# A change to a kernel

A Trainium2 kernel in raw Bass. Each change is traced through the code before it is run; then its result is given, and at the end why.

## The inputs

The reference program's inputs, by name, type and shape:

~~~text
x: float32 [2, 256, 64, 64]
L0_conv_gn_gamma: float32 [256]
L0_conv_gn_beta: float32 [256]
L0_conv_w_qkv: float32 [768, 256]
L0_conv_w_proj: float32 [256, 256]
L0_conv_b_proj: float32 [256]
L1_conv_W: float32 [256, 4]
L1_conv_b: float32 [256]
L2_conv_w1: float32 [64, 256]
L2_conv_bn1_g: float32 [64]
L2_conv_bn1_b: float32 [64]
L2_conv_bn1_m: float32 [64]
L2_conv_bn1_v: float32 [64]
L2_conv_woff: float32 [27, 64, 3, 3]
L2_conv_boff: float32 [27]
L2_conv_w2: float32 [64, 64, 3, 3]
L2_conv_dcn_b: float32 [64]
L2_conv_bn2_g: float32 [64]
L2_conv_bn2_b: float32 [64]
L2_conv_bn2_m: float32 [64]
L2_conv_bn2_v: float32 [64]
L2_conv_w3: float32 [256, 64]
L2_conv_bn3_g: float32 [256]
L2_conv_bn3_b: float32 [256]
L2_conv_bn3_m: float32 [256]
L2_conv_bn3_v: float32 [256]
L3_conv_gn1_g: float32 [256]
L3_conv_gn1_b: float32 [256]
L3_conv_dw1: float32 [256, 1, 7, 7]
L3_conv_pw1: float32 [18, 256, 1, 1]
L3_conv_pwb1: float32 [18]
L3_conv_w1: float32 [256, 256, 3, 3]
L3_conv_b1: float32 [256]
L3_conv_gn2_g: float32 [256]
L3_conv_gn2_b: float32 [256]
L3_conv_dw2: float32 [256, 1, 7, 7]
L3_conv_pw2: float32 [18, 256, 1, 1]
L3_conv_pwb2: float32 [18]
L3_conv_w2: float32 [256, 256, 3, 3]
L3_conv_b2: float32 [256]
~~~

## The kernel

This version passes the check below. Parts that the changes do not touch are left out, as marked.

~~~python
from contextlib import ExitStack
import numpy as np
import concourse.bass as bass
from concourse import mybir
F32, F16, I32 = mybir.dt.float32, mybir.dt.float16, mybir.dt.int32
ALU = mybir.AluOpType
ACT = mybir.ActivationFunctionType
AX = mybir.AxisListType
B, C, H, W = 2, 256, 64, 64
PIX = H * W
CH = C // 128
NT = PIX // 128
NHEAD, D = 4, 64
CB = 64
EPS = 1e-5
CHUNK = 512
NCH = PIX // CHUNK
TY = H + 2
KK = 9
ROWS2, ROWS7 = H + 2, H + 6
O2, O3 = 27, 18
# ... lines 22 to 24 left out
QB = PIX // CHUNK
# ... lines 26 to 29 left out
GN0_G, GN0_B, BN3_G, BN3_B, BN3_M, BN3_V, GN1_G, GN1_B, B1, GN2_G, GN2_B, B2 = range(12)
BN1_G, BN1_B, BN1_M, BN1_V, DCN_B, BN2_G, BN2_B, BN2_M, BN2_V = range(9)
def program(nc, x, wqkv, wproj, pos_l, pos_r, vec, vec64, w1, woff, boff, w2, w3, dw, pw, pwb, wd,
            ident, mean32, mean8, sel2, sel3, base2, base3, out):
    ctx = ExitStack()
    with ctx:
        def sb(name, shape, dt=F32):
            return ctx.enter_context(nc.sbuf_tensor(name, shape, dt))
        def sem(name):
            return ctx.enter_context(nc.semaphore(name))
        table64 = [nc.dram_tensor(f"corners64_{b}", (TY * TY, 4 * CB), F32, kind="Internal").ap() for b in range(B)]
        table256 = [nc.dram_tensor(f"corners256_{b}", (TY * TY, 4 * C), F32, kind="Internal").ap() for b in range(B)]
        between = nc.dram_tensor("between", (128, CH, PIX), F32, kind="Internal").ap()
        resid = [nc.dram_tensor(f"resid{b}", (128, CH, PIX), F32, kind="Internal").ap() for b in range(B)]
        img1 = sb("img1", [128, CH, ROWS7 * W])
        X = img1[:, :, 3 * W:3 * W + PIX]
        wqkv_s = sb("wqkv_s", [128, CH, 3 * C])
        wproj_s = sb("wproj_s", [128, CH, C])
        pos_r_s = sb("pos_r_s", [38, C])
        vec_s = sb("vec_s", [128, 12, CH])
# ... lines 50 to 60 left out
        sel3_s = sb("sel3_s", [7 * O3, 7 + O3])
# ... lines 62 to 82 left out
            def f32(self, *dims, parts=128, dt=F32):
                n = int(np.prod(dims))
                words = n if dt != F16 else n // 2
                view = arena[0:parts, self.at:self.at + words]
                self.at += words
                assert self.at <= ARENA, self.at
                if dt != F32:
                    view = view.bitcast(dt)
                if len(dims) > 1:
                    names = "abcd"[:len(dims)]
                    view = view.rearrange(f"p ({' '.join(names)}) -> p {' '.join(names)}",
                                          **dict(zip(names, dims)))
                return view
# ... lines 96 to 105 left out
        RC = att.f32(CHUNK)
# ... lines 107 to 110 left out
        POSL = [att.f32(2, C, parts=38) for _ in range(2)]
        img0 = Carver().f32(CH, ROWS7 * W)
        IMG = [img0, img1]
        INNER = [im[:, :, 3 * W:3 * W + PIX] for im in IMG]
        side_at = CH * ROWS7 * W
        bot = Carver(side_at)
        HP2 = bot.f32(ROWS2 * W, parts=CB)
        TS2 = [bot.f32(4, CB)]
        T2 = [bot.f32(CHUNK, parts=3 * O2)]
        BASE2 = bot.f32(NT, O2)
        OFF2 = bot.f32(NT, O2)
        NS2 = bot.f32(CHUNK, parts=CB)
        TAPS = NCH * KK
# ... lines 124 to 130 stand in the diff
        TS3 = off.f32(4, C)
        FR3 = shared.f32(NT, O3)
        FL3 = shared.f32(NT, O3)
        W4_3 = off.f32((TAPS + 1) * 16)
        IDX3 = off.f32((TAPS + 3) * 4, dt=I32)
        local_at = max(bot.at, off.at)
# ... lines 137 to 145 left out
        H2 = [one.f32(128, parts=CB) for _ in range(2)]
        TS2.append(passing.f32(4, CB))
        T2.append(passing.f32(CHUNK, parts=3 * O2))
        MASK2 = passing.f32(NT, KK)
        FR2 = passing.f32(NT, O3)
        FL2 = passing.f32(NT, O3)
        CO2 = passing.f32(NT, O3)
        two = Carver(local_at)
        WD = two.f32(KK, CH, C)
        WS3 = two.f32(3, 16)
        IS3 = two.f32(3, 4, dt=I32)
        SAMP = [two.f32(4, C) for _ in range(3)]
# ... lines 158 to 163 stand in the diff
        dve_step = sem("dve_step")
        act_step = sem("act_step")
        pool_step = sem("pool_step")
# ... lines 167 to 195 left out
        x_back = sem("x_back")
        rectified = sem("rectified")
        borders = sem("borders")
# ... lines 199 to 204 stand in the diff
        tp_free = sem("tp_free")
        ts_ready = sem("ts_ready")
        ts_free0 = sem("ts_free0")
        ts_free1 = sem("ts_free1")
        t_ps = sem("t_ps")
        t_ready = sem("t_ready")
        off_ready = sem("off_ready")
# ... lines 212 to 221 left out
        e_free = sem("e_free")
        chain = sem("chain")
        st_ps = sem("st_ps")
        st_ready = sem("st_ready")
        prod_ready = sem("prod_ready")
# ... lines 227 to 232 stand in the diff
        wd_loaded = sem("wd_loaded")
        arrived = sem("arrived")
        go_act = sem("go_act")
# ... lines 236 to 245 left out
        def chunk(n):
            return bass.ds(n * CHUNK, CHUNK)
        units = [("k", 0, c) for c in range(QB)] + [("q", 0, c) for c in range(QB)]
        units += [("qk"[i % 2], 1, i // 2) for i in range(2 * QB)] + [("v", 0, j) for j in range(NT // 2)]
        first = list(range(QB + 2))
# ... lines 251 to 273 left out
        def _(sp):
# ... lines 275 to 303 left out
            for tab, cc in ((table64[0], CB), (table64[1], CB), (table256[0], C), (table256[1], C)):
                rows = tab.rearrange("(y x) c -> y x c", y=TY)
                for yy in (0, H, H + 1):
                    sp.dma_start(tab.rearrange("(y x) c -> y (x c)", y=TY)[yy, :].rearrange("(p f) -> p f", p=128),
                                     ZERO[:, 0:TY * 4 * cc // 128]).then_inc(borders, 16)
                for xx in (0, W, W + 1):
                    sp.dma_start(rows[1:H, xx, :], ZERO[0:H - 1, 0:4 * cc]).then_inc(borders, 16)
                n_borders += 6
            def table_writes(p, n, stage, table, cc):
                sp.wait_ge(ts_ready, 1)
                sp.sem_inc(ts_ready, -1)
                rows = table.rearrange("(y x) (k c) -> y x k c", y=TY, k=4)
                for dy in range(2):
                    for dx in range(2):
                        for r in range(2):
                            dst = rows[bass.ds(8 * n + r + 1 - dy, 4, 2), 1 - dx:1 - dx + W, 2 * dy + dx, :]
                            sp.dma_start(dst.rearrange("y x c -> x y c"),
                                             stage[r * W:(r + 1) * W, :, :]).then_inc(ts_free[p], 16)
# ... lines 322 to 379 left out
            for i in range(4):
                at = slice(i * PIX // 4, (i + 1) * PIX // 4)
                sp.dma_start(INNER[0][:, :, at], between[:, :, at]).then_inc(x_back, 16)
            meet()
            go()
            with sp.Fori(0, NCH // 2) as n2:
                for p in range(2):
                    table_writes(p, 2 * n2 + p, TS2[p], table64[1], CB)
# ... lines 388 to 395 left out
            def keep_residual(b, n):
                sp.wait_ge(rectified, CH * (n + 1))
                sp.dma_start(resid[b][:, :, chunk(n)], INNER[b][:, :, chunk(n)]).then_inc(spilled[0], 16)
            def tables_and_residuals(b, stage, table, cc):
# ... lines 400 to 417 stand in the diff
            go()
            tables_and_residuals(1, TS2[0], table64[0], CB)
            meet()
# ... lines 421 to 427 left out
            tables_and_residuals(0, TS3, table256[1], C)
            meet()
            sp.sem_inc(rectified, -CH * NCH)
            sp.sem_inc(weighted, -NT)
            sp.sem_inc(summed_up, -NT)
            go()
# ... lines 434 to 441 stand in the diff
            sp.sem_inc(evicted, -CH * NCH)
            go()
# ... lines 444 to 451 stand in the diff
            sp.sem_inc(evicted, -CH * NCH)
            go()
            sp.dma_start(WD, wd[1]).then_inc(wd_loaded, 16)
            fetch_residual(1)
            meet()
            go()
# ... lines 458 to 469 stand in the diff
            fetch_residual(0)
            meet()
            go()
            with sp.Fori(0, NCH) as g:
                group_done(0, g)
# ... lines 475 to 480 stand in the diff
        @block.gpsimd
        def _(pool):
            pool.memset(w2_s[:, 4, :], 0.0).then_inc(pool_step, 1)
            pool.wait_ge(pool_step, 1)
            pool.sem_inc(pool_step, -1)
            pool.memset(minus_half[:, :], -0.5).then_inc(pool_step, 1)
            pool.wait_ge(pool_step, 1)
            pool.sem_inc(pool_step, -1)
            pool.memset(ZERO, 0.0).then_inc(pool_step, 1)
            pool.wait_ge(pool_step, 1)
            pool.sem_inc(pool_step, -1)
# ... lines 492 to 502 left out
            for b in range(B):
                inverse_root(grs[:, :])
                for what, value in ((COEF, 0.0), (MSTAT, 0.0), (ONES, 1.0)):
                    pool.memset(what, value).then_inc(pool_step, 1)
                pool.wait_ge(pool_step, 3)
                pool.sem_inc(pool_step, -3)
                for h in range(2):
                    pool.memset(COEF[64 * h:64 * h + 1, :], ROW_COEF).then_inc(pool_step, 1)
                pool.wait_ge(pool_step, 2)
                pool.sem_inc(pool_step, -2)
# ... lines 513 to 530 left out
                for n in range(STEPS):
# ... lines 532 to 535 left out
                    if kc == 1:
                        pool.tensor_tensor(SUMS[u % 2][:, 0, :], P[(n - 1) % 4][:, 0, :], P[n % 4][:, 0, :],
                                           ALU.add).then_inc(sum_a, 2)
                    elif kc > 1:
                        pool.wait_ge(sum_a, n)
                        pool.tensor_tensor(SUMS[u % 2][:, 0, :], SUMS[u % 2][:, 0, :], P[n % 4][:, 0, :],
                                           ALU.add).then_inc(sum_a, 1)
# ... lines 543 to 554 left out
            for at in (0, (H + 1) * W):
                pool.memset(HP2[:, at:at + W], 0.0).then_inc(pool_step, 1)
            for at in (0, (H + 3) * W):
                for im in IMG:
                    pool.memset(im[:, :, at:at + 3 * W], 0.0).then_inc(pool_step, 1)
            pool.memset(IDX2[:, NT:NT + 4, :], 0).then_inc(pool_step, 1)
            pool.wait_ge(pool_step, 7)
            pool.sem_inc(pool_step, -7)
# ... lines 563 to 574 left out
            def gathers256(b):
                with pool.Fori(0, TAPS // 3) as i:
                    for k in range(3):
                        pool.wait_ge(is_ready, 1)
                        pool.sem_inc(is_ready, -1)
                        for t in range(4):
# ... lines 581 to 583 left out
                            pool.indirect_dma_start(
                                G3[4 * k + t].rearrange("p a c -> p (a c)"), None, table256[b],
# ... lines 586 to 588 left out
            meet()
            meet()
# ... lines 591 to 596 stand in the diff
            meet()
            pool.memset(IDX3[:, TAPS * 4:], 0).then_inc(pool_step, 1)
            pool.memset(W4_3[:, TAPS * 16:], 0.0).then_inc(pool_step, 1)
            pool.wait_ge(pool_step, 2)
            pool.sem_inc(pool_step, -2)
# ... lines 602 to 617 left out
        def _(pe):
            mm, tr = nc.tensor.matmul, nc.tensor.transpose
# ... lines 620 to 755 left out
            def offset_conv(table, img, halves, ksize, wts, tbuf, no, sel):
                ko = ksize * no
                def rows(blk, p):
                    first = True
                    for half in range(halves):
                        for ky in range(ksize):
                            last = mm(ps[0:ko, 2 + p, :], wts(half, ky), img(half)[:, bass.ds((8 * blk + ky) * W, CHUNK)],
                                      start=first, stop=(half == halves - 1 and ky == ksize - 1))
                            first = False
                    last.then_inc(t_ps, 1)
                def shifted(p):
                    pe.wait_ge(t_ready, 1)
                    pe.sem_inc(t_ready, -1)
# ... lines 769 to 773 left out
                    last.then_inc(off_ready, 1)
# ... lines 775 to 791 left out
            def table2(n, p):
# ... lines 793 to 796 left out
                for t in range(4):
                    last = tr(ps[:, 1, t * CB:(t + 1) * CB], HP2[:, bass.ds((8 * n + 1) * W + t * 128, 128)],
# ... lines 799 to 804 left out
            def side_shifted(tbuf, ksize, no, sel):
                pe.wait_ge(side_bank, 1)
                pe.sem_inc(side_bank, -1)
                for t in range(4):
# ... lines 809 to 814 stand in the diff
            def side_conv1(n):
                pe.wait_ge(side_bank, 1)
                pe.sem_inc(side_bank, -1)
                for half in range(CH):
                    last = mm(ps[0:CB, 5, :], w1_s[:, half, :], INNER[0][:, half, chunk(n)],
                              start=(half == 0), stop=(half == CH - 1))
                last.then_inc(h1_ready, 1)
            def side_table2():
                pe.wait_ge(stage_ready, 1)
                pe.sem_inc(stage_ready, -1)
                pe.wait_ge(side_bank, 1)
                pe.sem_inc(side_bank, -1)
# ... lines 827 to 829 left out
            def side_rows2(n):
                for ky in range(3):
                    last = mm(ps[0:3 * O2, 4, :], woff_s[:, ky, :], HP2[:, bass.ds((8 * n + ky) * W, CHUNK)],
                              start=(ky == 0), stop=(ky == 2))
                last.then_inc(t_ps, 1)
            def side_table3(part):
# ... lines 836 to 838 left out
                pe.wait_ge(side_bank, 1)
                pe.sem_inc(side_bank, -1)
# ... lines 841 to 846 left out
            def side_rows3(b, n, some):
                for i in some:
                    half, ky = i // 7, i % 7
                    last = mm(ps[0:7 * O3, 4, :], WO[:, half, ky, :], IMG[b][:, half, bass.ds((8 * n + ky) * W, CHUNK)],
                              start=(i == 0), stop=(i == 13))
                    if i == 13:
                        last.then_inc(t_ps, 1)
            def products64(side):
# ... lines 855 to 870 left out
                def mixed(p):
                    for i in range(5):
                        rows = 128 if i < 4 else CB
                        last = mm(ps[0:CB, 2, 0:128], w2_s[0:rows, i, :], SMT2[p][0:rows, i, :],
# ... lines 875 to 878 left out
                    pe.wait_ge(e_free, 1)
                    pe.sem_inc(e_free, -1)
                    for oh in range(CH):
                        last = mm(ps[:, 3, oh * 128:(oh + 1) * 128], w3_s[:, oh * 128:(oh + 1) * 128],
                                  H2[p], start=True, stop=True)
                    last.then_inc(e_ready, 1)
                def beside(n, q, first, ahead, last):
                    if side == 64:
                        if q == 0 and not last:
# ... lines 888 to 894 stand in the diff
                            side_rows2(n)
# ... lines 896 to 906 stand in the diff
                        if not (last and q == 3):
                            summed(4 * n + q + 1, (q + 1) % 4)
                        else:
                            staged_sums()
                        mixed(q % 2)
                if side == 64:
# ... lines 913 to 918 left out
                summed(0, 0, begins=True)
                four(0, first=True)
                with pe.Fori(1, NCH - 2) as n:
                    four(n)
                four(NCH - 2, ahead=False)
                four(NCH - 1, ahead=False, last=True)
                side_shifts_done()
# ... lines 926 to 932 stand in the diff
                        if t % 2 == 0:
                            pe.wait_ge(half_done, 2 * tap + t // 2 + 1 + NG // 2)
# ... lines 935 to 938 left out
                def tap(g, k):
                    if k == 0:
                        pe.wait_ge(evicted, CH * g + CH)
                    for oh in range(CH):
                        for half in range(CH):
                            last = mm(ps[:, 6 + oh, :],
                                      WD[:, k, half, oh * 128:(oh + 1) * 128], ST[k % 3][:, half, :],
                                      start=(k == 0 and half == 0), stop=(k == KK - 1 and half == CH - 1))
                        if k == KK - 1:
                            last.then_inc(o_ready, 1)
                    if k < KK - 1:
                        last.then_inc(st_free, 1)
# ... lines 951 to 954 left out
                        transposes(KK * g + k + 1, (k + 1) % 3)
                    tap(g, k)
# ... lines 957 to 968 stand in the diff
                            beside(g, k, first, last)
                        staged_tap(g, k, last and k == KK - 1)
                if side is not None:
# ... lines 972 to 977 left out
                nine(0, first=True)
                with pe.Fori(1, NCH - 1) as g:
                    nine(g)
# ... lines 981 to 987 stand in the diff
            meet()
            gn_means(mean8_s)
# ... lines 990 to 1008 left out
        def _(act):
            af = nc.scalar.activation
# ... lines 1011 to 1013 left out
            for b in range(B):
                act.wait_ge(scalar_in, 1)
                act.sem_inc(scalar_in, -1)
                af(X[:, 1, :], X[:, 1, :], ACT.Identity, scale=gsc[:, 1:2], bias=gbi[:, 1:2]).then_inc(act_step, 1)
# ... lines 1018 to 1026 left out
                def sums_copy(u):
# ... lines 1028 to 1030 left out
                    af(RC, ps[:, 7, :], ACT.Copy).then_inc(aux_done, 1)
# ... lines 1032 to 1040 left out
                def raw_output(u):
# ... lines 1042 to 1044 left out
                    af(ORAW[u % 2], ps[:, 6, :], ACT.Copy).then_inc(o_done, 1)
                def unit_copy(i):
# ... lines 1047 to 1052 left out
                    af(to, ps[:, i % 4, :], ACT.Copy).then_inc(unit_copied, 1)
# ... lines 1054 to 1079 left out
            for n in range(NCH):
# ... lines 1081 to 1083 left out
                af(HP2[:, (8 * n + 1) * W:(8 * n + 9) * W], ps[half, 0, :], ACT.Relu, scale=bnf1[half, 0:1],
                   bias=bnf1[half, 1:2]).then_inc(stage_ready, 1)
            def side_hidden(n):
# ... lines 1087 to 1089 left out
                af(HP2[:, bass.ds((8 * n + 1) * W, CHUNK)], ps[0:CB, 5, :], ACT.Relu, scale=bnf1[0:CB, 0:1],
                   bias=bnf1[0:CB, 1:2]).then_inc(side_copied, 1)
                act.wait_ge(side_copied, 1)
                act.sem_inc(side_copied, -1)
                act.sem_inc(side_bank, 1)
                act.sem_inc(stage_ready, 1)
            def side_normal(b, n, half):
                at = chunk(n)
                af(NS3[:, half, :], INNER[b][:, half, at], ACT.Relu,
                   scale=gsc[:, half:half + 1], bias=gbi[:, half:half + 1])
                af(INNER[b][:, half, at], INNER[b][:, half, at], ACT.Relu,
                   scale=gsc[:, half:half + 1], bias=gbi[:, half:half + 1]).then_inc(stage_ready, 1)
            def side_copy(to, width, begins, ends):
                act.wait_ge(side_ps, 1)
                act.sem_inc(side_ps, -1)
                if begins:
                    act.wait_ge(ts_free0, 16 * 8)
                    act.sem_inc(ts_free0, -16 * 8)
                af(to.rearrange("p a b -> p (a b)"), ps[:, 5, 0:width], ACT.Copy).then_inc(side_copied, 1)
                act.wait_ge(side_copied, 1)
                act.sem_inc(side_copied, -1)
                act.sem_inc(side_bank, 1)
                if ends:
                    act.sem_inc(ts_ready, 1)
            def side_copy2():
# ... lines 1115 to 1120 stand in the diff
                    act.wait_ge(summed_up, t + NG2 + 1)
                    af(SMT2[p][:, 0:4, :].rearrange("p a b -> p (a b)"), ps[:, 6 * p, :],
                       ACT.Copy).then_inc(smt_ready, 1)
                    af(SMT2[p][0:CB, 4, :], ps[0:CB, 1, 0:128], ACT.Copy).then_inc(smt_ready, 1)
                    af(IS2[:, q, :], IDX2[:, bass.ds(t + 4, 1), :].rearrange("p a k -> p (a k)"), ACT.Copy).then_inc(is_ready, 1)
                def activated(p):
# ... lines 1127 to 1149 stand in the diff
                    side_copy2()
                    side_hidden(1)
                else:
                    for half in range(CH):
                        side_normal(1, 0, half)
                    for part in range(2):
                        side_copy3(part)
# ... lines 1157 to 1163 stand in the diff
                four(NCH - 1, ahead=False, last=True)
            def copies256(b, turn, layer, side):
                def weights(j, k):
                    af(WS3[:, k, :], W4_3[:, bass.ds(j * 16, 16)], ACT.Copy).then_inc(act_step, 1)
                def products(i, k):
                    act.wait_ge(act_step, 1)
                    act.sem_inc(act_step, -1)
                    for h in range(2):
# ... lines 1172 to 1174 left out
                        for t in (2 * h, 2 * h + 1):
                            af(ps[:, h, (t % 2) * C:(t % 2 + 1) * C], G3[4 * k + t][:, 0, :], ACT.Copy,
                                   scale=WS3[:, k, 4 * t:4 * t + 1]).then_inc(prod_ready, 1)
                    weights(3 * i + k + 1, (k + 1) % 3)
                    af(IS3[:, k, :], IDX3[:, bass.ds((3 * i + k + 3) * 4, 4)], ACT.Copy).then_inc(is_ready, 1)
                def staged(k):
                    act.wait_ge(st_ps, 1)
                    act.sem_inc(st_ps, -1)
                    act.wait_ge(st_free, 1)
# ... lines 1184 to 1211 stand in the diff
                    for half in range(CH):
                        side_normal(side, 0, half)
                    for part in range(2):
                        side_copy3(part)
# ... lines 1216 to 1228 stand in the diff
            af(MASK2, OFF2[:, :, O3:O2], ACT.Sigmoid).then_inc(mask_ready, 1)
            meet()
            copies64(64)
            meet()
            af(MASK2, OFF2[:, :, O3:O2], ACT.Sigmoid).then_inc(mask_ready, 1)
# ... lines 1234 to 1249 left out
        def _(dve):
            v = nc.vector
            dve.sem_inc(aol_free, 2)
            dve.sem_inc(side_bank, 1)
# ... lines 1254 to 1257 left out
            dve.sem_inc(e_free, 1)
# ... lines 1259 to 1261 left out
            dve.sem_inc(st_free, 3)
            dve.sem_inc(evicted, CH)
# ... lines 1264 to 1266 left out
            def fold(sc, bi, g, bb, m, var, extra=None):
                v.tensor_scalar(sc, var, EPS, None, ALU.add).then_inc(dve_step, 1)
# ... lines 1269 to 1283 left out
                else:
# ... lines 1285 to 1290 left out
                    v.tensor_tensor(bi, bi, bb, ALU.add).then_inc(dve_step, 1)
# ... lines 1292 to 1299 left out
            def group_stats(src, parts):
                for c in range(8):
                    if c % 2 == 0:
                        dve.wait_ge(parts[c // 2], 16)
                        dve.sem_inc(parts[c // 2], -16)
# ... lines 1305 to 1309 left out
            def group_norm(gamma, beta):
# ... lines 1311 to 1318 left out
                v.tensor_tensor(mv[:, :, 1], mv[:, :, 1], gsq[:, :], ALU.add).then_inc(dve_step, 1)
# ... lines 1320 to 1333 left out
                v.tensor_scalar(grs[:, :], gvar[:, :], EPS, None, ALU.add).then_inc(dve_step, 1)
# ... lines 1335 to 1339 left out
                v.tensor_tensor(gsc[:, :], grs[:, :], vec_s[:, gamma, :], ALU.mult).then_inc(dve_step, 1)
# ... lines 1341 to 1345 left out
                v.tensor_tensor(gbi[:, :], vec_s[:, beta, :], gtm[:, :], ALU.subtract).then_inc(dve_step, 1)
                dve.wait_ge(dve_step, 1)
                dve.sem_inc(dve_step, -1)
            def table_and_offsets(stage, pv, off, base, ksize, tbuf, sel, no):
# ... lines 1350 to 1359 left out
                def block(blk, p):
                    dve.wait_ge(t_ps, 1)
                    dve.sem_inc(t_ps, -1)
# ... lines 1363 to 1367 left out
                    for i, kx in enumerate(others):
# ... lines 1369 to 1371 left out
                        v.scalar_tensor_tensor(rows[:, :, to], moved[:, :, at], sel[:, kx:kx + 1], rows[:, :, to],
                                               op0=ALU.mult, op1=ALU.add).then_inc(
# ... lines 1374 to 1376 left out
                    dve.wait_ge(off_ready, 1)
                    dve.sem_inc(off_ready, -1)
                    v.tensor_tensor(off.rearrange("p a b -> p (a b)")[:, at], ps[:, 6 + p, 0:4 * no],
                                        base.rearrange("p a b -> p (a b)")[:, at], ALU.add).then_inc(off_free, 1)
# ... lines 1381 to 1388 left out
            def corners(off, co, fr, fl, w4, idx, sorted_by, mask=None):
                v.tensor_scalar(co, off[:, :, 0:O3], 0.0, float(H + 1), ALU.max, ALU.min).then_inc(dve_step, 1)
# ... lines 1391 to 1411 left out
                v.scalar_tensor_tensor(co[:, :, 0:KK], fl2[:, :, :, 0], float(TY), fl2[:, :, :, 1],
                                            op0=ALU.mult, op1=ALU.add).then_inc(dve_step, 1)
# ... lines 1414 to 1418 left out
                v.tensor_scalar(co, fr, -1.0, 1.0, ALU.mult, ALU.add).then_inc(dve_step, 1)
# ... lines 1420 to 1440 left out
            for b in range(B):
# ... lines 1442 to 1444 left out
                v.tensor_scalar(X[:, 0, :], X[:, 0, :], gsc[:, 0:1], gbi[:, 0:1], ALU.mult, ALU.add).then_inc(dve_step, 1)
# ... lines 1446 to 1468 left out
                def add_b(n):
# ... lines 1470 to 1475 left out
                    if kc == 1:
                        v.tensor_tensor(SUMS[u % 2][:, 1, :], P[(n - 1) % 4][:, 1, :], P[n % 4][:, 1, :],
                                        ALU.add).then_inc(sum_b, 2)
                    else:
                        dve.wait_ge(sum_b, n)
                        v.tensor_tensor(SUMS[u % 2][:, 1, :], SUMS[u % 2][:, 1, :], P[n % 4][:, 1, :],
                                        ALU.add).then_inc(sum_b, 1)
# ... lines 1483 to 1508 left out
                with dve.Fori(0, NCH // 2) as n2:
                    for p in range(2):
                        for oh in range(CH):
# ... lines 1512 to 1516 left out
                            v.tensor_tensor(X[:, oh, at], ps[:, 2 * p + oh, :], X[:, oh, at], ALU.add).then_inc(projected, 1)
# ... lines 1518 to 1524 left out
            def bias_base(base, bias):
                dve.wait_ge(base_loaded, 16)
                dve.sem_inc(base_loaded, -16)
                v.tensor_tensor(base, base, bias.unsqueeze(1).to_broadcast([128, NT, bias.shape[1]]), ALU.add).then_inc(dve_step, 1)
# ... lines 1529 to 1545 left out
            def side_shifts(ksize, tbuf, sel, no):
                dve.wait_ge(t_ps, 1)
                dve.sem_inc(t_ps, -1)
                moved = ps[0:ksize * no, 4, :].rearrange("q (y x) -> q y x", x=W)
                rows = tbuf.rearrange("q (y x) -> q y x", x=W)
                mid = ksize // 2
                v.tensor_scalar(rows, moved, sel[:, mid:mid + 1], None, ALU.mult).then_inc(chain, 1)
                others = [kx for kx in range(ksize) if kx != mid]
                for i, kx in enumerate(others):
                    dve.wait_ge(chain, i + 1)
                    to = slice(max(0, mid - kx), W - max(0, kx - mid))
                    at = slice(max(0, kx - mid), W - max(0, mid - kx))
                    v.scalar_tensor_tensor(rows[:, :, to], moved[:, :, at], sel[:, kx:kx + 1], rows[:, :, to],
                                           op0=ALU.mult, op1=ALU.add).then_inc(
                                               chain if kx < ksize - 1 else t_ready, 1)
                dve.sem_inc(chain, -(ksize - 1))
            def side_offsets(n, off, base, no):
                at = bass.ds(n * 4 * no, 4 * no)
                dve.wait_ge(off_ready, 1)
                dve.sem_inc(off_ready, -1)
                v.tensor_tensor(off.rearrange("p a b -> p (a b)")[:, at], ps[:, 5, 0:4 * no],
# ... lines 1567 to 1574 stand in the diff
                side_offsets(n, OFF3, BASE3, O3)
            def sums64(b, turn0, side):
                def weigh(t, turn, q):
                    w = ps[:, 7, q * KK * 4:(q + 1) * KK * 4]
                    v.tensor_copy(w, W4_2.rearrange("p a k c -> p (a k c)")[:, bass.ds(t * KK * 4, KK * 4)]).then_inc(dve_step, 1)
                    dve.wait_ge(dve_step, 1)
                    dve.sem_inc(dve_step, -1)
                    dve.wait_ge(summed_up, t + 1)
                    dve.wait_ge(g2_ready[q], (turn + 1 + turn0 * (NT // NG2)) * 16 * KK)
                    dve.sem_inc(gathers_seen, 1)
                    v.tensor_tensor(PR2[q].rearrange("p q (k c) -> p k q c", k=KK),
                                    G2[q].rearrange("p k (q c) -> p k q c", q=4),
                                    w.rearrange("p (k q) -> p k q", q=4).unsqueeze(3).to_broadcast([128, KK, 4, CB]),
                                    ALU.mult).then_inc(weighted, 1)
                def residual(t):
# ... lines 1590 to 1592 left out
                    for oh in range(CH):
                        last = v.scalar_tensor_tensor(INNER[b][:, oh, at], ps[:, 3, oh * 128:(oh + 1) * 128],
                                                      bn3s[:, oh:oh + 1], INNER[b][:, oh, at], op0=ALU.mult, op1=ALU.add)
                    last.then_inc(e_free, 1)
                def rectify(n):
                    for half in range(CH):
                        at = chunk(n)
                        v.tensor_scalar(INNER[b][:, half, at], INNER[b][:, half, at], bn3b[:, half:half + 1], 0.0,
                                        ALU.add, ALU.max).then_inc(rectified, 1)
                def statistics(n):
                    dve.wait_ge(rectified, CH * n + CH)
                    for half in range(CH):
                        last = v.bn_stats(bnst[:, half, bass.ds(n, 1), :].rearrange("p a b -> p (a b)"),
                                          INNER[b][:, half, chunk(n)])
                    return last
                def beside(n, q, first):
                    if first:
                        return
                    if q == 1:
# ... lines 1612 to 1649 stand in the diff
                    for corner in range(1, 4):
                        for t in (2 * h, 2 * h + 1):
                            acc = ps[:, h, (t % 2) * C:(t % 2 + 1) * C]
                            if corner > 1:
                                dve.wait_ge(chain, 2 * (corner - 2) + t % 2 + 1)
                            last = v.scalar_tensor_tensor(SAMP[k][:, t, :] if corner == 3 else acc,
                                                          G3[4 * k + t][:, corner, :],
                                                          WS3[:, k, 4 * t + corner:4 * t + corner + 1], acc,
                                                          op0=ALU.mult, op1=ALU.add)
# ... lines 1659 to 1662 left out
                def statistics(g):
                    dve.wait_ge(evicted, CH * g + 2 * CH)
                    for half in range(CH):
                        last = v.bn_stats(bnst[:, half, bass.ds(g, 1), :].rearrange("p a b -> p (a b)"),
                                          INNER[b][:, half, chunk(g)])
                    return last
                def residual_back():
                    dve.wait_ge(x_back, 64)
                    dve.sem_inc(x_back, -64)
# ... lines 1672 to 1698 stand in the diff
            bias_base(BASE2, boff_s[:, :])
            meet()
# ... lines 1701 to 1741 left out
        for kx in range(ks):
# ... lines 1743 to 1754 left out
    at = np.arange(C)[None, :] * NPOS + np.arange(NPOS)[:, None]
# ... lines 1756 to 1799 left out
~~~

## The check

Each version is built for the chip and then run in the instruction-level simulator with its race detector on. The run must end, and the outputs must be finite and agree with the reference within bounds. A version can fail by a data race, a semaphore race, a deadlock, NaN or inf, wrong values, a read of memory that it has not written, or a refusal by the build. The simulator fills memory that was never written with NaN and refuses most reads of bytes that still belong to an earlier tile. The race detector takes semaphore waits and drains, with what follows from them, as order. Queue order serves between TensorE's matmuls and transposes, except in the row-tile case below; on another engine it does not order a compute instruction's write after an earlier compute instruction's read, whatever the distance. It also counts as data races, when nothing orders them, two engines on one PSUM bank and 32-partition quadrant, reads included; two matmuls from different row tiles of one tiling mode into one bank and quadrant; and two Pool instructions in which different Q7 cores both read or both write the same 16 partitions, the cores being counted from each operand's start partition. A wait on an engine's compute instruction covers its earlier compute instructions. Most reads of SBUF or PSUM bytes last written under another tensor's name are refused, padding included.

## Change 1, to the kernel above

~~~diff
--- before.py
+++ after.py
@@ -124,7 +124,9 @@
         off = Carver(side_at)
         WO = off.f32(CH, 7, 7 * O3)
         BASE3 = off.f32(NT, O3)
-        T3 = [off.f32(CHUNK, parts=7 * O3)]
+        WP = W + 6
+        T3 = off.f32(CHUNK, parts=7 * O3)
+        TP3 = off.f32(8 * WP, parts=7 * O3)
         OFF3 = off.f32(NT, O3)
         shared = Carver(off.at)
         NS3 = off.f32(CH, CHUNK)
@@ -158,6 +160,7 @@
         ST = [two.f32(CH, CHUNK) for _ in range(3)]
         NG = 12
         G3 = [two.f32(4, C) for _ in range(NG)]
+        OUTS = wqkv_s[:, :, 0:CHUNK]
         ZERO = Carver(att.at).f32(4 * C)
         ps = ctx.enter_context(nc.psum_tensor("ps", [128, 8, CHUNK], F32))
         loaded = sem("loaded")
@@ -199,6 +202,8 @@
         side_ps = sem("side_ps")
         side_bank = sem("side_bank")
         side_copied = sem("side_copied")
+        rows_copied = sem("rows_copied")
+        shifted_in = sem("shifted_in")
         h1_ready = sem("h1_ready")
         stage_ready = sem("stage_ready")
         tp_ready = sem("tp_ready")
@@ -227,6 +232,7 @@
         half_done = sem("half_done")
         st_free = sem("st_free")
         o_ready = sem("o_ready")
+        finished = sem("finished")
         evicted = sem("evicted")
         fo_sent = sem("fo_sent")
         bnf1_sent = sem("bnf1_sent")
@@ -400,18 +406,29 @@
                 table_writes(0, 0, stage, table, cc)
                 with sp.Fori(0, NCH - 1) as n:
                     table_writes(0, n + 1, stage, table, cc)
+                    if cc == C:
+                        column_shifts()
                     keep_residual(b, n)
+                if cc == C:
+                    column_shifts()
                 keep_residual(b, NCH - 1)
                 sp.wait_ge(ts_free[0], 16 * 8)
                 sp.wait_ge(spilled[0], 16 * NCH)
                 sp.sem_inc(spilled[0], -16 * NCH)
+            def column_shifts():
+                sp.wait_ge(rows_copied, 1)
+                sp.sem_inc(rows_copied, -1)
+                for kx in range(7):
+                    at = slice(kx * O3, (kx + 1) * O3)
+                    sp.dma_start(T3[at, :].rearrange("q (y x) -> q y x", x=W),
+                                 TP3[at, :].rearrange("q (y x) -> q y x", x=WP)[:, :, kx:kx + W]).then_inc(shifted_in, 16)
             def fetch_residual(b):
                 for i in range(4):
                     at = slice(i * PIX // 4, (i + 1) * PIX // 4)
                     sp.dma_start(INNER[b][:, :, at], resid[b][:, :, at]).then_inc(x_back, 16)
             def group_done(b, g):
                 for oh in range(CH):
-                    sp.wait_ge(evicted, CH * g + oh + CH + 1)
+                    sp.wait_ge(finished, CH * g + oh + 1)
                     sp.dma_start(out[b:b + 1, oh * 128:(oh + 1) * 128, chunk(g)]
                                      .rearrange("o p n -> p (o n)"), INNER[b][:, oh, chunk(g)]).then_inc(fo_sent, 16)
             meet()
@@ -434,8 +451,11 @@
             sp.dma_start(WD, wd[0]).then_inc(wd_loaded, 16)
             meet()
             go()
-            with sp.Fori(0, NCH) as n:
-                table_writes(0, n, TS3, table256[0], C)
+            table_writes(0, 0, TS3, table256[0], C)
+            with sp.Fori(0, NCH - 1) as n:
+                table_writes(0, n + 1, TS3, table256[0], C)
+                column_shifts()
+            column_shifts()
             sp.wait_ge(ts_free[0], 16 * 8)
             meet()
             sp.sem_inc(half_done, -2 * TAPS)
@@ -444,8 +464,11 @@
             sp.dma_start(BASE3, base3).then_inc(base_loaded, 16)
             meet()
             go()
-            with sp.Fori(0, NCH) as n:
-                table_writes(0, n, TS3, table256[1], C)
+            table_writes(0, 0, TS3, table256[1], C)
+            with sp.Fori(0, NCH - 1) as n:
+                table_writes(0, n + 1, TS3, table256[1], C)
+                column_shifts()
+            column_shifts()
             sp.wait_ge(ts_free[0], 16 * 8)
             meet()
             sp.sem_inc(half_done, -2 * TAPS)
@@ -458,12 +481,15 @@
             table_writes(0, 0, TS3, table256[0], C)
             with sp.Fori(0, NCH - 1) as g:
                 table_writes(0, g + 1, TS3, table256[0], C)
+                column_shifts()
                 group_done(1, g)
+            column_shifts()
             group_done(1, NCH - 1)
             sp.wait_ge(ts_free[0], 16 * 8)
             sp.wait_ge(fo_sent, 16 * NCH * CH)
             sp.sem_inc(fo_sent, -16 * NCH * CH)
             meet()
+            sp.sem_inc(finished, -CH * NCH)
             sp.sem_inc(half_done, -2 * TAPS)
             sp.sem_inc(evicted, -CH * NCH)
             go()
@@ -475,6 +501,7 @@
             sp.wait_ge(fo_sent, 16 * NCH * CH)
             sp.sem_inc(fo_sent, -16 * NCH * CH)
             meet()
+            sp.sem_inc(finished, -CH * NCH)
             sp.sem_inc(half_done, -2 * TAPS)
             sp.sem_inc(evicted, -CH * NCH)
             go()
@@ -591,6 +618,9 @@
             meet()
             gathers64(1)
             meet()
+            pool.memset(TP3, 0.0).then_inc(pool_step, 1)
+            pool.wait_ge(pool_step, 1)
+            pool.sem_inc(pool_step, -1)
             inverse_root(grs[:, :])
             meet()
             gathers64(0)
@@ -809,6 +839,15 @@
                     last = mm(ps[:, 5, t * no:(t + 1) * no], tbuf[:, t * 128:(t + 1) * 128],
                               sel[:, ksize:ksize + no], start=True, stop=True)
                 last.then_inc(off_ready, 1)
+            def side_shifted3():
+                pe.wait_ge(shifted_in, 16 * 7)
+                pe.sem_inc(shifted_in, -16 * 7)
+                pe.wait_ge(side_bank, 1)
+                pe.sem_inc(side_bank, -1)
+                for t in range(4):
+                    last = mm(ps[:, 5, t * O3:(t + 1) * O3], T3[:, t * 128:(t + 1) * 128],
+                              sel3_s[:, 7:7 + O3], start=True, stop=True)
+                last.then_inc(off_ready, 1)
             def side_shifts_done():
                 pe.wait_ge(t_ready, 1)
                 pe.sem_inc(t_ready, -1)
@@ -888,7 +927,7 @@
                             side_table2()
                         if q == 1 and ahead:
                             side_conv1(n + 2)
-                        if q == 2:
+                        if q == (1 if last else 2):
                             if not first:
                                 side_shifts_done()
                                 side_shifted(T2[0], 3, O2, sel2_s)
@@ -896,11 +935,12 @@
                     else:
                         if q < 2 and not last:
                             side_table3(q)
-                        if q == 2 and not first:
+                        at = 1 if last else 2
+                        if q == at and not first:
                             side_shifts_done()
-                            side_shifted(T3[0], 7, O3, sel3_s)
-                        if q >= 2:
-                            side_rows3(1, n, range(7 * (q - 2), 7 * (q - 1)))
+                            side_shifted3()
+                        if at <= q < at + 2:
+                            side_rows3(1, n, range(7 * (q - at), 7 * (q - at + 1)))
                 def four(n, first=False, ahead=True, last=False):
                     for q in range(4):
                         beside(n, q, first, ahead, last)
@@ -926,7 +966,7 @@
                 if side == 64:
                     side_shifted(T2[0], 3, O2, sel2_s)
                 else:
-                    side_shifted(T3[0], 7, O3, sel3_s)
+                    side_shifted3()
             def products256(side, new_weights=False):
                 def transposes(tap, k):
                     for t in range(4):
@@ -957,12 +997,13 @@
                 def beside(n, k, first, last):
                     if k < 2 and not last:
                         side_table3(k)
-                    if k == 2 and not first:
+                    at = 1 if last else 2
+                    if k == at and not first:
                         side_shifts_done()
-                    if k == 4 and not first:
-                        side_shifted(T3[0], 7, O3, sel3_s)
-                    if k >= 2:
-                        side_rows3(side, n, range(2 * (k - 2), 2 * (k - 1)))
+                    if k == 6 and not first:
+                        side_shifted3()
+                    if at <= k < at + 7:
+                        side_rows3(side, n, range(2 * (k - at), 2 * (k - at + 1)))
                 def nine(g, first=False, last=False):
                     for k in range(KK):
                         if side is not None:
@@ -981,7 +1022,7 @@
                 nine(NCH - 1, last=True)
                 if side is not None:
                     side_shifts_done()
-                    side_shifted(T3[0], 7, O3, sel3_s)
+                    side_shifted3()
             meet()
             meet()
             products64(64)
@@ -1115,6 +1156,15 @@
                 side_copy(TS2[0], 4 * CB, True, True)
             def side_copy3(part):
                 side_copy(TS3[:, 2 * part:2 * part + 2, :], 2 * C, part == 0, part == 1)
+            def side_rows_copy():
+                act.wait_ge(t_ps, 1)
+                act.sem_inc(t_ps, -1)
+                af(TP3.rearrange("q (y x) -> q y x", x=WP)[:, :, 3:3 + W],
+                   ps[0:7 * O3, 4, :].rearrange("q (y x) -> q y x", x=W), ACT.Copy).then_inc(side_copied, 1)
+                act.wait_ge(side_copied, 1)
+                act.sem_inc(side_copied, -1)
+                act.sem_inc(t_ready, 1)
+                act.sem_inc(rows_copied, 1)
             def copies64(side):
                 def staged2(t, q):
                     p = q % 2
@@ -1127,23 +1177,27 @@
                     act.wait_ge(d_ready, 1)
                     act.sem_inc(d_ready, -1)
                     af(H2[p], ps[0:CB, 2, 0:128], ACT.Relu, scale=bnf[:, 2:3], bias=bnf[:, 3:4]).then_inc(h2_ready, 1)
-                def beside(n, q, ahead, last):
+                def beside(n, q, first, ahead, last):
                     if side == 64:
                         if q == 0 and not last:
                             side_copy2()
                         if q == 1 and ahead:
                             side_hidden(n + 2)
                     else:
+                        if q == 0 and not first:
+                            side_rows_copy()
+                        if q == 2 and last:
+                            side_rows_copy()
                         if q < 2 and not last:
                             side_copy3(q)
                         if q >= 2 and ahead:
                             side_normal(1, n + 2, q - 2)
-                def four(n, ahead=True, last=False):
+                def four(n, first=False, ahead=True, last=False):
                     for q in range(4):
                         if not (last and q == 3):
                             staged2(4 * n + q + 1, (q + 1) % 4)
                         activated(q % 2)
-                        beside(n, q, ahead, last)
+                        beside(n, q, first, ahead, last)
                 af(IS2.rearrange("p a k -> p (a k)"), IDX2[:, 0:4, :].rearrange("p a k -> p (a k)"), ACT.Copy).then_inc(is_ready, 4)
                 if side == 64:
                     side_hidden(0)
@@ -1157,7 +1211,7 @@
                     for half in range(CH):
                         side_normal(1, 1, half)
                 staged2(0, 0)
-                four(0)
+                four(0, first=True)
                 with act.Fori(1, NCH - 2) as n:
                     four(n)
                 four(NCH - 2, ahead=False)
@@ -1184,28 +1238,36 @@
                     act.sem_inc(st_free, -1)
                     for half in range(CH):
                         af(ST[k][:, half, :], ps[:, 2 + half, :], ACT.Copy).then_inc(st_ready, 1)
-                def output(g):
+                def output(g, begins=False):
                     for oh in range(CH):
                         act.wait_ge(o_ready, 1)
                         act.sem_inc(o_ready, -1)
                         if oh == CH - 1:
                             act.sem_inc(st_free, 1)
-                        af(INNER[b][:, oh, chunk(g)], ps[:, 6 + oh, :], ACT.Identity,
-                                bias=vec_s[:, B1, oh:oh + 1]).then_inc(evicted, 1)
-                def beside(n, k, ahead, last):
+                        if layer == 0:
+                            af(INNER[b][:, oh, chunk(g)], ps[:, 6 + oh, :], ACT.Identity,
+                               bias=vec_s[:, B1, oh:oh + 1]).then_inc(evicted, 1)
+                        else:
+                            if not begins:
+                                act.wait_ge(finished, CH * g + oh - CH + 1)
+                            af(OUTS[:, oh, :], ps[:, 6 + oh, :], ACT.Identity,
+                               bias=vec_s[:, B2, oh:oh + 1]).then_inc(evicted, 1)
+                def beside(n, k, first, ahead, last):
+                    if k == 1 and not first:
+                        side_rows_copy()
                     if 2 <= k <= 3 and not last:
                         side_copy3(k - 2)
                     if 5 <= k <= 6 and ahead:
                         side_normal(side, n + 2, k - 5)
-                def nine(g, first=False, ahead=True, last=False):
+                def nine(g, first=False, second=False, ahead=True, last=False):
                     for k in range(KK):
                         products(3 * g + k // 3, k % 3)
                         if k > 0 or not first:
                             staged((k - 1) % 3)
-                        if k == 1 and not first and layer == 0:
-                            output(g - 1)
+                        if k == 1 and not first:
+                            output(g - 1, second)
                         if side is not None:
-                            beside(g, k, ahead, last)
+                            beside(g, k, first, ahead, last)
                 weights(0, 0)
                 af(IS3.rearrange("p a t -> p (a t)"), IDX3[:, 0:12], ACT.Copy).then_inc(is_ready, 3)
                 if side is not None:
@@ -1216,13 +1278,15 @@
                     for half in range(CH):
                         side_normal(side, 1, half)
                 nine(0, first=True)
-                with act.Fori(1, NCH - 2) as g:
+                nine(1, second=True)
+                with act.Fori(2, NCH - 2) as g:
                     nine(g)
                 nine(NCH - 2, ahead=False)
                 nine(NCH - 1, ahead=False, last=True)
                 staged(2)
-                if layer == 0:
-                    output(NCH - 1)
+                output(NCH - 1)
+                if side is not None:
+                    side_rows_copy()
                 act.wait_ge(act_step, 1)
                 act.sem_inc(act_step, -1)
             meet()
@@ -1567,8 +1631,6 @@
                                 base.rearrange("p a b -> p (a b)")[:, at], ALU.add).then_inc(side_bank, 1)
             def side_shifts2():
                 side_shifts(3, T2[0], sel2_s, O2)
-            def side_shifts3():
-                side_shifts(7, T3[0], sel3_s, O3)
             def side_offsets2(n):
                 side_offsets(n, OFF2, BASE2, O2)
             def side_offsets3(n):
@@ -1612,38 +1674,36 @@
                         rectify(n - 1)
                     if q == 3:
                         statistics(n - 1)
-                    if q == 0:
-                        (side_shifts2 if side == 64 else side_shifts3)()
-                    if q == 2:
+                    if q == 0 and side == 64:
+                        side_shifts2()
+                    if q == (2 if side == 64 else 3):
                         (side_offsets2 if side == 64 else side_offsets3)(n - 1)
                 def four(n, first=False, last=False):
                     for q in range(4):
-                        if not last or q == 0:
-                            weigh(4 * n + q + 3, n + (q + 3) // 4, (q + 3) % 4)
+                        if not last or q < 2:
+                            weigh(4 * n + q + 2, n + (q + 2) // 4, (q + 2) % 4)
                         residual(4 * n + q)
                         beside(n, q, first)
-                for q in range(3):
+                        if last and q == 2 and side == 64:
+                            side_shifts2()
+                for q in range(2):
                     weigh(q, 0, q)
                 four(0, first=True)
                 with dve.Fori(1, NCH - 1) as n:
                     four(n)
                 four(NCH - 1, last=True)
-                (side_shifts2 if side == 64 else side_shifts3)()
                 (side_offsets2 if side == 64 else side_offsets3)(NCH - 1)
+                dve.wait_ge(e_free, 1)
                 rectify(NCH - 1)
                 statistics(NCH - 1).then_inc(dve_step, 1)
                 dve.wait_ge(dve_step, 1)
                 dve.sem_inc(dve_step, -1)
             def sums256(b, layer, side):
-                def output(g):
+                def finish(g):
                     for oh in range(CH):
-                        dve.wait_ge(o_ready, 1)
-                        dve.sem_inc(o_ready, -1)
-                        if oh == CH - 1:
-                            dve.sem_inc(st_free, 1)
-                        v.scalar_tensor_tensor(INNER[b][:, oh, chunk(g)], ps[:, 6 + oh, :],
-                                               vec_s[:, B2, oh:oh + 1], INNER[b][:, oh, chunk(g)],
-                                               op0=ALU.add, op1=ALU.add).then_inc(evicted, 1)
+                        dve.wait_ge(evicted, CH * g + oh + CH + 1)
+                        v.tensor_tensor(INNER[b][:, oh, chunk(g)], OUTS[:, oh, :], INNER[b][:, oh, chunk(g)],
+                                        ALU.add).then_inc(finished, 1)
                 def sampled(k, h):
                     dve.wait_ge(prod_ready, 2)
                     dve.sem_inc(prod_ready, -2)
@@ -1672,27 +1732,23 @@
                 def nine(g, first=False):
                     for k in range(KK):
                         sampled(k % 3, 0)
-                        if k == 1 and not first and layer == 1:
-                            output(g - 1)
                         sampled(k % 3, 1)
+                        if k == 4 and not first and layer == 1:
+                            finish(g - 1)
                         if k == 4 and not first and layer == 0:
                             statistics(g - 1)
-                        if side is not None and not first:
-                            if k == 1:
-                                side_shifts3()
-                            if k == 7:
-                                side_offsets3(g - 1)
+                        if side is not None and not first and k == 8:
+                            side_offsets3(g - 1)
                 nine(0, first=True)
                 if layer == 1:
                     residual_back()
                 with dve.Fori(1, NCH) as g:
                     nine(g)
+                if side is not None:
+                    side_offsets3(NCH - 1)
                 if layer == 1:
-                    output(NCH - 1)
-                if side is not None:
-                    side_shifts3()
-                    side_offsets3(NCH - 1)
-                if layer == 0:
+                    finish(NCH - 1)
+                else:
                     statistics(NCH - 1).then_inc(dve_step, 1)
                     dve.wait_ge(dve_step, 1)
                     dve.sem_inc(dve_step, -1)
~~~

### Trace

1. Hunks in order.
   - Carver: T3 becomes one buffer; TP3 (8×70 words, 126 partitions) is added, moving OFF3 and all after it.
   - `OUTS` is a view of wqkv_s; new semaphores are `rows_copied`, `shifted_in` and `finished`.
   - SP: `column_shifts` (7 DMAs TP3→T3) joins four table loops; `group_done` waits `finished`; two resets are added.
   - Pool: TP3 is set to zero.
   - PE: `side_shifted3` replaces `side_shifted(T3[0]…)`; the last trip's rows start one slot earlier.
   - ACT: `side_rows_copy` (bank 4→TP3) is added; `output` evicts both layers, layer 1 into OUTS.
   - DVE: `side_shifts3` and `output` go, `finish` comes, `weigh` leads by 2, `e_free` is waited before the last `rectify`.

2. Layout, words past side_at. WO 0–1764, BASE3 –2340, T3 –2852, TP3 –3412, OFF3 –3988, NS3 –5012, TS3 –6036, W4_3 (73×16) –7204, IDX3 (300) –7504. In `bot`: HP2 0–4224, TS2 –4480, T2 –4992, BASE2 –5856, OFF2 –6720, NS2 –7232. So local_at moves from 7232 to 7504, 272 words or 1088 bytes. `two` ends at 8960+7504+23100 = 39564 words. ARENA and several sb tensors are left out, so the total cannot be formed; this stays a residual risk.

3. Does the Pool memset hit live bytes? TP3 lies wholly within HP2's words. The memset follows `gathers64(1)` and `meet()`, and the other engines meet after `copies64(64)`. HP2's last `side_rows2` is waited through t_ps, t_ready and off_ready before that meet. Afterwards ACT reads OFF2 (5856 on), not TP3's range. TS3 now reaches 6036, over OFF2's start, but `side_copy3` writes it only in the next phase's `copies64`. The OFF2 `corners` call is not printed; the mask is made before that phase. Closed on the visible lines.

4. Who writes TP3 before the DMAs read it? The memset writes all 560 words, waits pool_step, and a meet follows; ACT writes only columns 3:67 of each 70. The borders keep zero, since no later printed access writes 2852–3412. A slice `kx:kx+W` gives source column x+kx−3, as the removed masked shifts did. DMA may start at partition 18·kx, and ACT reads 126 partitions of bank 4 from partition 0: legal.

5. Can TP3, T3 or bank 4 race?
   - Block n: PE rows3 raises t_ps; ACT copies, waits side_copied, then raises t_ready and rows_copied. SP issues 7 DMAs; PE waits 112.
   - PE writes bank 4 only after `side_shifts_done`.
   - PE reads T3 before the last rows3 of block n+1 (k=6 against k=8, or k=7 in the last trip; q=2 against q=3). That t_ps covers the read, so the next DMAs into T3 follow it.
   - PE has waited shifted_in before that t_ps, so ACT's next write of TP3 follows the DMA reads.
   Each single-count semaphore is taken down before its next raise by the same chain.

6. Counts. ACT in 64-phase: q=0 for n=1..7, plus q=2 of n=7: 8. In 256-phase: k=1 for g=1..7, plus the tail: 8. SP: 7 in the loop plus 1. PE: 7 plus 1. DVE offsets: blocks 0–6 inside, 7 after. All agree.

7. Does the last trip deadlock? In 64-phase n=7, PE at q=1 needs t_ready from ACT's q=0, then side_bank, free since DVE's q=3 of n=6. Rows 0–6 at q=1 and 7–13 at q=2 raise t_ps before PE's `mixed`, which ACT's q=2 `activated` needs. DVE takes block 6 at q=3, freeing bank 5 for PE's tail. In 256-phase g=7, PE at k=1 waits for ACT's k=1 copy. Tap 0 already waited on `evicted` 16, from ACT's output(6) in that slot, ahead of the copy. ACT's staged(0) uses transposes issued at PE k=8 of g=6. The chain advances.

8. SP order: table n+1, column n, then residual or group n. Table n+1 is staged at trip n; column n at trip n+1, k=1; finish(n) at trip n+1, k=4. The order matches production. PE's wait at k=6 for column n needs, of SP's groups, only group n−1, finished at trip n, k=4. No cycle.

9. OUTS. output(0) has begins=True; output(1) waits finished 1 then 2, raised by finish(0) in nine(1). output(7) waits 13 and 14, from finish(6) in nine(7), k=4. finish(g) waits evicted 2g+oh+3, which with the initial 2 means output(g)'s oh. So each write follows the read of the old contents. Does ACT's final output depend on DVE's tail? It needs finish(6) only, while DVE's side_offsets3(7) comes after it. `group_done` waits 2g+oh+1, exactly finish(g,oh). Both layer-1 resets follow a meet; layer 0 raises nothing. wqkv_s is 768 wide, so 512 fits; ACT writes OUTS before DVE reads it. Other late uses of wqkv_s, if any, are not printed.

10. Evicted banks 6 and 7: PE tap(g+1,0) waits evicted 2g+4, both ACT copies. st_free for tap 8 is now raised by ACT after o_ready. At staged(0) of group g, credits are at least 3+9g−1 against 9g+1 required, so it passes before output.

11. `weigh` lead of 2: prelude 0,1; trip n covers 4n+2..4n+5; the last trip 30, 31. PE's summed(4n+q+1) needs the preceding weigh. summed_up t+1 still guards the slot of t−4. No starvation.

12. Side 64's last trip: PE at q=1 does shifts_done, shifted(6), rows2(7); DVE at q=2 takes offsets 6, then shifts 7. T2 is rewritten after t_ps, which follows PE's read. HP2's last block was waited at n=6.

13. The removed shifts carried chain waits before rectify(7). `dve.wait_ge(e_free, 1)` replaces them: 1+32 raises less 32 takes, and DVE's e_ready wait for residual 31 follows the last take. Only residual 31 can meet it. The Trainium skill says VectorE queue order does not make a same-engine read-after-write safe, and the check takes only waits and drains, with what follows from them, as order there, so a wait or an explicit drain is needed, and the wait is there.

14. Forecast: no fault follows from the printed lines. The riskiest new access is the DMA into T3 against PE's reads, closed by t_ps coming after `side_shifted3`. What remains is the 1088-byte growth against an unseen ARENA, and an unseen late use of wqkv_s. A pass is expected.

Verdict before the run: it passes the check (chance of passing: 77 in 100).

### Result

The version passed the check. It also gave the right result on a Trainium2 chip.

## Why change 1 passed

A near version failed with a data race:

~~~text
RaceCondition: Single-core race (core 0)
READ(img1) without proper synchronization with prior op WRITE(img1) which is DVE instruction #2773, but this READ is only synchronized with DVE instructions through #2772.
Prior Instruction I-40439 : DVE TensorScalarPtr out=[dt.float32@img1_set+4160:[[8960, 128], [1, 128]]] in=[dt.float32@ps_set+1536:[[4096, 128], [1, 128]], dt.float32@bn3s_set:[[2, 128], [1, 1]], dt.float32@img1_set+4160:[[8960, 128], [1, 128]]] op0=AluOpType.mult reverse0=False op1=AluOpType.add reverse1=False apply_transpose=False is_tensor_scalar_addr=False is_scalar_tensor_tensor=True is_tensor_tensor_scan=False negate_second_output=False 
[cut]
~~~

From that version to this one:

~~~diff
--- before.py
+++ after.py
@@ -1694,4 +1694,5 @@
                 four(NCH - 1, last=True)
                 (side_offsets2 if side == 64 else side_offsets3)(NCH - 1)
+                dve.wait_ge(e_free, 1)
                 rectify(NCH - 1)
                 statistics(NCH - 1).then_inc(dve_step, 1)
~~~

It could most easily have broken at the tail of `sums64`, where `rectify(NCH - 1)` reads `INNER[b]` bytes that `residual(31)` has just written on the same engine. The kernel before the change ran `side_shifts` after `four(NCH - 1, last=True)`. Its `dve.wait_ge(chain, i + 1)` waits on a later DVE instruction, and by the check's rule that covers the earlier ones, `residual(31)` included. The change moves `side_shifts2` ahead of `residual(31)` and drops `side_shifts3`, so that cover goes.

The near version differs only by lacking `dve.wait_ge(e_free, 1)`. Its message names the write: `img1_set+4160` is 192 + 31·128, `INNER[1]` half 0, from `ps_set+1536`, bank 3. That is `residual(31)`, oh = 0. The message does not print the reader; it is likely `rectify(7)`, half 0. Cover "through #2772" likely comes by `off_ready`, #2772 being the last instruction of `side_shifts2`.

With the line, e_free can be 1 there only through `residual(31)`: 1 + 32 raises − 32 takes. Its increment sits on oh = 1 and covers oh = 0.

The deciding rule is the checker's: on VectorE only waits and drains, with what follows from them, order. The skill page agrees that a same-engine read-after-write needs more than queue order, but it measured that one intervening DVE op removes the staleness. Several stand here, so chip harm from the near version is doubtful; no chip run of it is shown.

The trace in hindsight. The forecast was right. Step 13 decided it: it saw that the chain waits before `rectify(7)` went and that the `e_free` wait replaces them, with 1 + 32 − 32 leaving only residual 31 to meet it. Step 14 ranked the DMA into T3 as riskiest; the near version shows the `residual(31)` bytes were a real one.



Step 13's `e_ready` wait in `residual` stands in left-out lines. Step 2 left the ARENA total open, and step 9 left later uses of `wqkv_s` open; step 3 left an unprinted `corners` call. The pass settles the space doubt for the build, and found no fault from the other two in this run.

To carry over. When a change moves or removes a block on VectorE, list the semaphore waits that leave with it, and check whether a later read of bytes that the engine just wrote still has a wait on that write or on a later instruction.
